# A change to a kernel

A Trainium2 kernel in raw Bass. Each change is traced through the code before it is run; then its result is given, and at the end why.

## The inputs

From the reference program:

~~~python
kernel_name = 'mk_conv_attn_hybrid_d2_conv_nchw256_r4_00a84d'
~~~

The reference program's inputs, by name, type and shape:

~~~text
x: float32 [4, 64, 16, 16]
L0_conv_Wg: float32 [32, 64]
L0_conv_bg: float32 [32]
L0_conv_Wt: float32 [32, 64]
L0_conv_bt: float32 [32]
L0_conv_Wp: float32 [32, 64]
L0_conv_bp: float32 [32]
L0_conv_Wo: float32 [64, 32]
L0_conv_bo: float32 [64]
L1_attn_W_attn: float32 [64, 192]
L1_attn_W_proj: float32 [64, 64]
L1_ffn_Wr: float32 [64, 8]
L1_ffn_br: float32 [8]
L1_ffn_W1: float32 [8, 64, 64]
L1_ffn_b1: float32 [8, 64]
L1_ffn_g1: float32 [8, 64]
L1_ffn_be1: float32 [8, 64]
L1_ffn_m1: float32 [8, 64]
L1_ffn_v1: float32 [8, 64]
L1_ffn_W2: float32 [8, 64, 64]
L1_ffn_b2: float32 [8, 64]
L1_ffn_g2: float32 [8, 64]
L1_ffn_be2: float32 [8, 64]
L1_ffn_m2: float32 [8, 64]
L1_ffn_v2: float32 [8, 64]
L1_ffn_Wo: float32 [8, 64, 64]
L1_ffn_bo: float32 [8, 64]
~~~

## The kernel

This version passes the check below. Parts that the changes do not touch are left out, as marked.

~~~python
from contextlib import ExitStack
import numpy as np
import concourse.bass as bass
from concourse import mybir
F32 = mybir.dt.float32
F32R = mybir.dt.float32r
BF16 = mybir.dt.bfloat16
ALU = mybir.AluOpType
ACT = mybir.ActivationFunctionType
X = mybir.AxisListType.X
P = 128
MASKED = -3.0e38
EPS_LN = 1e-5
EPS_BN = 1e-3
SHAPES = dict(B=4, C=64, CI=32, E=8)
ROWS = {"conv": SHAPES["C"] + 1}
ROLE_THETA, ROLE_PHI, ROLE_Q, ROLE_K = range(4)
PACKS = {
    "conv": (("th4", 256), ("vx", 129), ("g", 65), ("woT", 64)),
    "ident": (("ident", 128), ("roles", 4), ("experts", 8)),
    "attn": (("qk", 256), ("v", 64), ("proj", 64), ("causal", 128), ("bn", 40)),
    "ffn": (("w1", 512), ("w2", 512), ("wo", 256), ("wr", 8), ("br", 8), ("bo", 128)),
}
def columns(pack):
    at, start = {}, 0
    for name, n in PACKS[pack]:
        at[name] = slice(start, start + n)
        start += n
    return at, start
def laid_out(inputs):
    w = {n: np.asarray(inputs[n]) for n in inputs}
    C, CI, E = SHAPES["C"], SHAPES["CI"], SHAPES["E"]
# ... lines 33 to 37 left out
    B, N = w["x"].shape[0], w["x"].shape[2] * w["x"].shape[3]
# ... lines 39 to 45 left out
    e = np.arange(E)
    v["experts"][:] = p[:, None] % E == np.where(e // 2 % 2, e ^ 1, e)
    v = packs["conv"][1]
    for i, n in enumerate("tp"):
# ... lines 50 to 65 left out
    v["proj"][0:C, :] = w["L1_attn_W_proj"]
    v["causal"][:] = np.where(p[None, :] > p[:, None], MASKED, 0.0)
    for i in range(2):
        for j, n in enumerate(("g", "b", "m", "v", "be")):
# ... lines 70 to 88 left out
def conv_attention_moe(nc, a):
    B, C, H, W = a["out"].shape
    N = H * W
    CI, E = SHAPES["CI"], SHAPES["E"]
    NB = N // P
    HEADS, HS = 4, C // 4
    PAIRS = E * C // P
    assert (B, C, N, CI, NB, E, PAIRS) == (4, 64, 256, 32, 2, 8, 4)
    SB = 2
    HW = 2 * HS
    CX = 2 * C + 1
    with ExitStack() as ctx:
        def sb(name, shape, dt=F32):
            return ctx.enter_context(nc.sbuf_tensor(name, shape, dt))
        def ps(name, shape):
            return ctx.enter_context(nc.psum_tensor(name, shape, F32))
        def sem(name):
            return ctx.enter_context(nc.semaphore(name))
# ... lines 107 to 126 left out
        causal_bf = sb("causal_bf", [P, P], BF16)
        ones_r = sb("ones_r", [P, P], F32R)
        ones_f = sb("ones_f", [P, P])
        bn_var = sb("bn_var", [P, 2, PAIRS])
# ... lines 131 to 139 left out
        def per_batch(name, shape, dt=F32):
            return [sb(f"{name}{b}", shape, dt) for b in range(B)]
        def two(name, shape, dt=F32):
            return [sb(f"{name}{i}", shape, dt) for i in range(2)] * (B // 2)
        x1 = sb("x1", [C + 1, B, N])
        f_tmp = per_batch("f_tmp", [P, 2, N], F32R)
        th_s = per_batch("th_s", [P, N], F32R)
        ph_s = per_batch("ph_s", [P, N], F32R)
        vx = per_batch("vx", [P, NB, CX])
        m1 = per_batch("m1", [P, NB])
        diag1 = per_batch("diag1", [P, NB, P], F32R)
        p1 = per_batch("p1", [P, NB, N])
        r1 = per_batch("r1", [P, NB])
        t1 = per_batch("t1", [P, NB, C])
# ... lines 154 to 179 left out
        gwT = sb("gwT", [2 * E, N], F32R)
        cw = sb("cw", [P, N])
        h2 = sb("h2", [P, PAIRS, B * N])
        o_sb = sb("o_sb", [P, B // SB, N])
        A = ps("A", [P, 3, 512])
        PR = [ps(f"PR{i}", [P, 512]) for i in range(2)]
        Q = [ps(f"Q{i}", [P, 512]) for i in range(2)]
        M = ps("M", [P, 512])
        sums = [A[:, 2, 0:N], M[:, N:2 * N]]
        pv1 = [A[:, (b + 1) % 2, 0:NB * (C + 1)].rearrange("p (n c) -> p n c", n=NB) for b in range(B)]
        vps = Q[0][:, 0:NB * C]
        pv2 = M[:, N:2 * N]
        uT = M[:, 0:N]
        yTps = M[0:C, N:2 * N]
        x_in = [sem(f"x_in{i}") for i in range(2)]
        conv_in, ident_in, attn_in, ffn_in, out_done = map(
            sem, ("conv_in", "ident_in", "attn_in", "ffn_in", "out_done"))
        warm_ok = sem("warm_ok")
        filled = sem("filled")
        v_const = sem("v_const")
        vx_w, vxw_ok = sem("vx_w"), sem("vxw_ok")
        bn_step, bn_pow, wr_ok, sel_ok = map(sem, ("bn_step", "bn_pow", "wr_ok", "sel_ok"))
        f_ps, vx_ps, f_rnd, f_split, vx_ok = map(sem, ("f_ps", "vx_ps", "f_rnd", "f_split", "vx_ok"))
        s1_ps, m1_ok, d1_ok, s1t_ps, p1_ok, pv1_ps, r1_ok, t1_ok = map(
            sem, ("s1_ps", "m1_ok", "d1_ok", "s1t_ps", "p1_ok", "pv1_ps", "r1_ok", "t1_ok"))
        for i, l in enumerate(ln):
            for n in ("stats", "aggr", "eps", "pow", "xs", "T", "TT"):
                l["s_" + n] = sem(f"ln{i}_s_{n}")
        q_ps, k_ps, v_ps, q_rnd, k_rnd, k_split, q_ok, k_ok, v_ok = map(
            sem, ("q_ps", "k_ps", "v_ps", "q_rnd", "k_rnd", "k_split", "q_ok", "k_ok", "v_ok"))
        s2a_ps, s2b_ps, m2_ok, d2a_ok, d2b_ok, s2t_ps, p2_ok = map(
            sem, ("s2a_ps", "s2b_ps", "m2_ok", "d2a_ok", "d2b_ok", "s2t_ps", "p2_ok"))
        pv2_ps, u_ok, uT_ps, r2_ok, y2_ok, yT_ps, y_ok, pj_ps, t2_ok = map(
            sem, ("pv2_ps", "u_ok", "uT_ps", "r2_ok", "y2_ok", "yT_ps", "y_ok", "pj_ps", "t2_ok"))
        rows_done = sem("rows_done")
        layer_ps, relu_ok = ([sem(f"{name}{s}") for s in range(3)] for name in ("layer_ps", "relu_ok"))
        aff_ok = [sem(f"aff_ok{s}") for s in range(2)]
        xsum_ok = sem("xsum_ok")
        g_ps, g_step, g_exp, g_ok, gT_ps, gT_ok, wb_ps, cw_ps, cw_ok = map(
            sem, ("g_ps", "g_step", "g_exp", "g_ok", "gT_ps", "gT_ok", "wb_ps", "cw_ps", "cw_ok"))
        gated, l3_ps, o_ok = map(sem, ("gated", "l3_ps", "o_ok"))
        FILL = {"loads": 10, 1: 1, 2: 1}
        CONV_STEPS = 4
        KEYS_ON_PE = 1
        ATTN_SLOT = {4: 4, 5: 5, 5.1: 5, 5.2: 5, 5.3: 5, 5.5: 6, 5.6: 6, 6: 7, 6.1: 7, 6.2: 7, 7: 8, 7.1: 8, 8: 9, 8.1: 9, 8.15: 9, 9.9: 10, 8.2: 9,
                     8.25: 9, 9: 10, 9.1: 10, 10: 11, 10.2: 11}
        FFN_SLOT = {11.0: 13, 11.1: 13, 11.2: 14, 11.3: 15, 12.0: 16, 12.1: 16, 12.2: 16, 12.3: 16, 13.0: 16}
        FFN_PIECES = {11.0: (0, 0, 0), 11.1: (0, 0, 1), 11.2: (0, 0, 2), 11.3: (0, 0, 3),
                      12.0: (0, 1, 0), 12.1: (0, 1, 1), 12.2: (0, 1, 2), 12.3: (0, 1, 3), 13.0: (1, 0, 0)}
        SLOTS = 1 + ATTN_SLOT[10] + 2 * (B - 1)
        def slot_of(step, b):
            if step in FFN_SLOT:
                return FFN_SLOT[step] if b == 0 else None
            if step in (0.9, 1):
                return b + 1 if (b < 2) == (step == 1) else None
            if step in (10, 10.2) and (b == 2) != (step == 10.2):
                return None
            if step in (8.15, 8.25, 9.9) and b < B - 1:
                return None
            if step < CONV_STEPS:
                return int(step) + b
            return ATTN_SLOT[step] + 2 * b
        def schedule(*order):
            for slot in range(SLOTS):
                for step in order:
                    for b in range(B):
                        if slot_of(step, b) == slot:
                            yield step, b
        def diagonal(engine, out, m):
            n = m.shape[1]
            return engine.tensor_tensor(out, neg_ident[:, :].unsqueeze(1).to_broadcast([P, n, P]),
                                        m.unsqueeze(2).to_broadcast([P, n, P]), ALU.mult)
        def own_columns(v2_b, start):
            return v2_b[:, :, :, start:start + HS]
        SETS = [(0, 1), (2,), (3,)]
        SCORE_BANKS = [A[:, i, :] for i in range(2)]
        LAYER_BANKS = {(0, 0): (PR, PR), (0, 1): (SCORE_BANKS, PR), (1, 0): (SCORE_BANKS, PR), (1, 1): (SCORE_BANKS, PR),
                       (2, 0): (Q, PR), (2, 1): (Q, PR)}
        AFFINE = {0: (1, 3), 1: (0, 1), 2: ()}
        def order_of(s, i, q):
            return 2 * PAIRS // 2 * (q // 2) + 2 * i + q % 2 if s == 2 else PAIRS * i + q
        def layer(s, i, q):
            return order_of(s, i, q), LAYER_BANKS[s, i][q // 2][q % 2][:, 0:len(SETS[s]) * N]
        def finished(s, i, q):
            if i and q in AFFINE[s]:
                return aff_ok[s], AFFINE[s].index(q) + 1
            if s == 2:
                return relu_ok[s], order_of(s, i, q) + 1
            return relu_ok[s], PAIRS * i + len([p for p in range(q + 1) if not (i and p in AFFINE[s])])
        def columns_of(s):
            return slice(SETS[s][0] * N, (SETS[s][-1] + 1) * N)
        block = ctx.enter_context(nc.Block())
        @block.sync
        def _(sp):
            sp.dma_start(x1[:, 0, :], a["x1"][:, 0, :]).then_inc(x_in[0], 16)
            sp.dma_start(x1[:, 1:B, :], a["x1"][:, 1:B, :]).then_inc(x_in[1], 16)
            sp.dma_start(packs["attn"][:, :], a["pack_attn"]).then_inc(attn_in, 16)
            sp.dma_start(packs["ffn"][:, :], a["pack_ffn"]).then_inc(ffn_in, 16)
            ov = a["out"].rearrange("(s t) c h w -> s (t c) (h w)", t=SB)
            for s in range(B // SB):
                sp.wait_ge(o_ok, s + 1)
                sp.dma_start(ov[s], o_sb[:, s, :]).then_inc(out_done, 16)
            sp.wait_ge(out_done, 16 * (B // SB))
        @block.gpsimd
        def _(pool):
            pool.memset(ones_f[:, :], 1.0).then_inc(filled, 1)
            pool.memset(half[:, :], -0.5).then_inc(filled, 1)
            for i in range(2):
                pool.memset(own_columns(v2[i], HS), 1.0).then_inc(filled, 1)
            def root(i, b):
                pool.wait_ge(ln[i]["s_eps"], b + 1)
                pool.tensor_tensor(ln[i]["rs"][b][:, :], ln[i]["var"][b][:, :], half[:, 0:NB],
                                   ALU.pow).then_inc(ln[i]["s_pow"], 1)
            for step, b in schedule(9, 6, 10, 10.2, 7, 3, 0.9, 1):
                if step in (0.9, 1):
                    if b == 0:
                        pool.wait_ge(v_const, 2)
                        pool.wait_ge(filled, 2)
                    pool.wait_ge(m1_ok, b + 1)
                    diagonal(pool, diag1[b][:, :, :], m1[b][:, :]).then_inc(d1_ok, 1)
                if step == 3:
                    root(0, b)
                if step == 7 and b == 0:
                    pool.wait_ge(bn_step, 1)
# ... lines 304 to 313 left out
                if step in (10, 10.2) and 0 < b < B - 1:
                    pool.wait_ge(ln[1]["s_TT"], b + 1)
                    if b > 1:
                        pool.wait_ge(xsum_ok, b - 1)
                    first = (x2T[:, 0, :] if b == 1 else xsum[b - 2][:, :])
                    pool.tensor_tensor(xsum[b - 1][:, :], first, x2T[:, b, :],
                                       ALU.add).then_inc(xsum_ok, 1)
        @block.scalar
        def _(act):
            act.dma_start(packs["conv"][:, :], a["pack_conv"]).then_inc(conv_in, 16)
            act.dma_start(packs["ident"][:, :], a["pack_ident"]).then_inc(ident_in, 16)
            def copy(out, in_):
                return act.activation(out, in_, ACT.Copy)
            act.wait_ge(vx_w, 1)
            copy(conv_vx[:, 0:C], Q[1][0:C + 1, 0:C]).then_inc(vxw_ok, 1)
            def relu(s, i, q):
                n, bank = layer(s, i, q)
                out = (h2 if i else h1)[:, q, columns_of(s)]
                act.wait_ge(layer_ps[s], n + 1)
                act.activation(out, bank, ACT.Relu, bias=bn_c[:, i, q:q + 1],
                               scale=bn_s[:, i, q:q + 1]).then_inc(relu_ok[s], 1)
            def xT_copy(i, b, out, bank):
                act.wait_ge(ln[i]["s_T"], b + 1)
                copy(out, bank[:, 0:N]).then_inc(ln[i]["s_TT"], 1)
            for step, b in schedule(8, 10.2, 11.3, 0, 0.1, 2, 5.1, 5.2, 10, 8.2, 5, 11.0, 11.1, 5.6, 7, 11.2, 12.0, 12.2, 4):
                if step == 0:
                    act.wait_ge(f_ps, b + 1)
                    copy(f_tmp[b][:, :, :], Q[b % 2][:, :].rearrange("p (t n) -> p t n", t=2)).then_inc(f_rnd, 1)
                if step == 0.1:
                    act.wait_ge(vx_ps, b + 1)
                    copy(vx[b][:, :, :], PR[0][:, 0:NB * CX].rearrange("p (n c) -> p n c", n=NB)).then_inc(vx_ok, 1)
                if step == 2:
                    act.wait_ge(s1t_ps, b + 1)
                    act.activation(p1[b][:, :, :], Q[(b + 1) % 2][:, :].rearrange("p (n i) -> p n i", n=NB),
                                   ACT.Exp).then_inc(p1_ok, 1)
                if step == 4:
                    xT_copy(0, b, xT[b][:, :], Q[1] if b else PR[1])
                if step == 5:
                    act.wait_ge(v_ps, b + 1)
                    act.wait_ge(filled, 3 + b % 2)
                    if b > 1:
                        act.wait_ge(pv2_ps, b - 1)
                    copy(own_columns(v2[b], 0), vps.rearrange("p (n h d) -> p n h d", n=NB, h=HEADS)).then_inc(v_ok, 1)
                if step == 5.1:
                    if b > 1:
                        act.wait_ge(q_ok, b - 1)
                    act.wait_ge(q_ps, b + 1)
                    copy(qk_tmp[b][:, 0, :], PR[0][:, :]).then_inc(q_rnd, 1)
                if step == 5.2:
                    if b > 1:
                        act.wait_ge(k_ok, b - 1)
                    act.wait_ge(k_ps, b + 1)
                    copy(qk_tmp[b][:, 1, :], PR[1][:, :]).then_inc(k_rnd, 1)
                if step == 5.6 and b < KEYS_ON_PE:
                    act.wait_ge(k_split, b + 1)
                    copy(k_s[b][:, :, :].rearrange("p g n -> p (g n)"), PR[1][:, :]).then_inc(k_ok, 1)
                if step == 7:
                    if b > 1:
# ... lines 372 to 409 left out
        def _(v):
            def mul_add(out, in0, scalar, in1):
                return v.scalar_tensor_tensor(out=out, in0=in0, scalar=scalar, in1=in1, op0=ALU.mult, op1=ALU.add)
            v.memset(warm[:, :], 0.0).then_inc(warm_ok, 1)
            v.memset(ones_r[:, :].bitcast(F32), 1.0).then_inc(v_const, 1)
            v.wait_ge(ident_in, 16)
            v.tensor_scalar(neg_ident[:, :], ident, -1.0, None, ALU.mult).then_inc(v_const, 1)
            v.tensor_copy(ident_bf[:, :], ident).then_inc(v_const, 1)
            v.tensor_scalar(minus_hi[:, :], ident, role[ROLE_K], None, ALU.mult).then_inc(v_const, 1)
            def mask_constant():
                v.wait_ge(attn_in, 16)
                v.tensor_copy(causal_bf[:, :], packs["attn.causal"]).then_inc(v_const, 1)
            def norm_parameters(part):
                g, bb, m, var, be = (bn[:, :, j, :] for j in range(5))
                if part == 0:
                    v.wait_ge(attn_in, 16)
                    v.tensor_scalar(bn_var[:, :, :], var, EPS_BN, None, ALU.add).then_inc(bn_step, 1)
                    v.tensor_tensor(bn_d[:, :, :], bb, m, ALU.subtract).then_inc(bn_step, 1)
                    return
                v.wait_ge(bn_pow, 1)
                v.tensor_tensor(bn_s[:, :, :], g, bn_rs[:, :, :], ALU.mult).then_inc(bn_step, 1)
# ... lines 431 to 434 left out
            def expert_weights():
                v.wait_ge(ffn_in, 16)
                v.tensor_copy(pair_sel[:, :, :], packs["ident.experts"][0:2 * E, :].unsqueeze(2).to_broadcast([2 * E, E, C]))\
                    .then_inc(sel_ok, 1)
                v.tensor_scalar(wr4[:, :], wr, 1.0 / B, None, ALU.mult).then_inc(wr_ok, 1)
            def layer_norm(i, b, t, ready):
                l = ln[i]
                v.wait_ge(ready, b + 1)
                for n in range(NB):
                    v.bn_stats(l["st"][b][:, n, :], t[:, n, :]).then_inc(l["s_stats"], 1)
                for n in range(NB):
                    v.wait_ge(l["s_stats"], NB * b + n + 1)
                    v.bn_aggr(l["mv"][b][:, n, :], l["st"][b][:, n, :]).then_inc(l["s_aggr"], 1)
                v.wait_ge(l["s_aggr"], NB * (b + 1))
                v.tensor_scalar(l["var"][b][:, :], l["mv"][b][:, :, 1], EPS_LN, None, ALU.add).then_inc(l["s_eps"], 1)
            def affine(s, i, q):
                n, bank = layer(s, i, q)
                v.wait_ge(layer_ps[s], n + 1)
                v.wait_ge(bn_step, 5)
                v.tensor_scalar(h2[:, q, columns_of(s)], bank, bn_s[:, i, q:q + 1], bn_c[:, i, q:q + 1], ALU.mult,
                                ALU.add).then_inc(aff_ok[s], 1)
            def normed(i, b, t):
                l = ln[i]
                v.wait_ge(l["s_pow"], b + 1)
                for n in range(NB):
                    v.tensor_scalar(l["xs"][b][:, n, :, :], t[:, n, :].unsqueeze(1).to_broadcast([P, 2, C]),
                                    l["mv"][b][:, n, 0:1], l["rs"][b][:, n:n + 1],
                                    ALU.subtract, ALU.mult).then_inc(l["s_xs"], 1)
            for step, b in schedule(6, 8.1, 6.1, 6.2, 0.9, 1, 3, 0, 5.1, 5.3, 3.1, 9, 12.1, 9.1, 12.3, 8, 7, 2):
                if step == 0:
                    v.wait_ge(f_rnd, b + 1)
                    for i, (out, r) in enumerate(((th_s, ROLE_THETA), (ph_s, ROLE_PHI))):
                        mul_add(out[b][:, :], f_tmp[b][:, i, :].bitcast(F32), role[r],
                                Q[b % 2][:, i * N:(i + 1) * N]).then_inc(f_split, 1)
                if step in (0.9, 1):
                    v.wait_ge(s1_ps, b + 1)
                    v.tensor_reduce(m1[b][:, :], A[:, b % 2, :].rearrange("p (n j) -> p n j", n=NB), X,
                                    ALU.max).then_inc(m1_ok, 1)
                if step == 2 and b == 0:
                    mask_constant()
                    norm_parameters(0)
                if step == 3:
                    v.wait_ge(pv1_ps, b + 1)
                    v.reciprocal(r1[b][:, :], pv1[b][:, :, C]).then_inc(r1_ok, 1)
                    v.wait_ge(r1_ok, b + 1)
                    v.wait_ge(vx_ok, b + 1)
                    for n in range(NB):
                        i = mul_add(t1[b][:, n, :], pv1[b][:, n, 0:C], r1[b][:, n:n + 1], vx[b][:, n, C + 1:CX])
                    i.then_inc(t1_ok, 1)
                    layer_norm(0, b, t1[b], t1_ok)
                if step == 3.1:
                    normed(0, b, t1[b])
                if step == 7 and b == 0:
                    expert_weights()
                if step == 8 and b == 0:
                    norm_parameters(1)
                if step == 5.1:
                    v.wait_ge(q_rnd, b + 1)
                    mul_add(q_s[b][:, :, :].rearrange("p g n -> p (g n)"), qk_tmp[b][:, 0, :].bitcast(F32),
                            role[ROLE_Q], PR[0][:, :]).then_inc(q_ok, 1)
                if step == 5.3 and b >= KEYS_ON_PE:
                    v.wait_ge(k_rnd, b + 1)
                    mul_add(k_s[b][:, :, :].rearrange("p g n -> p (g n)"), qk_tmp[b][:, 1, :].bitcast(F32),
                            role[ROLE_K], PR[1][:, :]).then_inc(k_ok, 1)
                if step == 6:
                    v.wait_ge(s2a_ps, b + 1)
# ... lines 501 to 550 left out
            for s in range(B // SB):
                for q in range(PAIRS):
# ... lines 553 to 557 left out
                    if q in AFFINE[s]:
                        v.scalar_tensor_tensor(out=h, in0=h, scalar=0.0, in1=gate, op0=ALU.max, op1=ALU.mult)\
                            .then_inc(gated, 1)
                    else:
                        v.tensor_tensor(h, h, gate, ALU.mult).then_inc(gated, 1)
            v.wait_ge(cw_ok, 1)
# ... lines 564 to 567 left out
        def _(pe):
            def mm(out, lhsT, rhs, start=True, stop=True, **k):
                return pe.matmul(out, lhsT, rhs, start=start, stop=stop, **k)
            def keep_busy(step, bank):
                for _ in range(FILL[step]):
                    mm(bank, warm[:, 0:P], warm[:, 0:bank.shape[-1]])
            pe.wait_ge(warm_ok, 1)
            keep_busy("loads", M[:, :])
            pe.wait_ge(conv_in, 16)
            mm(Q[1][0:C + 1, 0:C], conv_g, conv_woT).then_inc(vx_w, 1)
            logits = [M[:, n * E:(n + 1) * E] for n in range(NB)]
            def transposed(i, b, bank):
                pe.wait_ge(ln[i]["s_xs"], NB * (b + 1))
                for n in range(NB):
                    last = pe.transpose(bank[:, n * P:(n + 1) * P],
                                        ln[i]["xs"][b][:, n, :, :].rearrange("p t c -> p (t c)"), ident)
                last.then_inc(ln[i]["s_T"], 1)
            def residual(*batches):
                pe.wait_ge(t2_ok, batches[-1] + 1)
                for n in range(NB):
                    for b in batches:
                        side = (b % SB) * C
                        mm(sums[b // SB][side:side + C, n * P:(n + 1) * P], t2[b][:, n, :], ident, start=(n == 0),
                           stop=False)
            def first_layer(s, q):
                n, bank = layer(s, 0, q)
                if s == 0 and q > 1:
                    pe.wait_ge(*finished(0, 0, q - 2))
                elif s == 1:
                    pe.wait_ge(*finished(0, 1, q))
                elif s == 2 and q > 1:
                    pe.wait_ge(*finished(1, 1, q))
                copy = slice((q % 2) * C, (q % 2) * C + C)
                mm(bank, w1[copy, q * P:(q + 1) * P],
                   x2T[copy, :, :].rearrange("p b n -> p (b n)")[:, columns_of(s)]).then_inc(layer_ps[s], 1)
            def second_layer(s, q):
                pe.wait_ge(*finished(s, 0, q + 1))
                if s == 0 and q == 0:
                    pe.wait_ge(p2_ok, 2 * B)
                for pair in (q, q + 1):
                    bank = layer(s, 1, pair)[1]
                    for e in range(2):
                        rows = slice(e * C, e * C + C)
                        to = ((e + pair) % 2) * C
                        last = mm(bank[to:to + C, :], w2[rows, pair, to:to + C], h1[rows, pair, columns_of(s)])
                    last.then_inc(layer_ps[s], 1)
            for step, b in schedule(8, 10.2, 6, 8.1, 8.15, 0.9, 3, 0, 0.1, 1, 2, 2.1, 5.1, 5, 10, 8.2, 8.25, 11.0, 7, 7.1, 5.5, 9,
                                    11.2, 12.0, 12.2, 9.9, 4):
                if step == 0:
                    pe.wait_ge(x_in[min(b, 1)], 16)
                    if b == 1:
                        pe.wait_ge(vxw_ok, 1)
                    if b > 1:
                        pe.wait_ge(f_split, 2 * (b - 1))
                    if b > 2:
                        pe.wait_ge(p1_ok, b - 2)
                    for i in range(2):
                        last = mm(Q[b % 2][:, i * N:(i + 1) * N], conv_th4[:, i, :], x1[:, b, :])
                    last.then_inc(f_ps, 1)
                if step == 0.1:
                    if b == 0:
                        pe.wait_ge(vxw_ok, 1)
                    else:
                        pe.wait_ge(vx_ok, b)
                    for n in range(NB):
                        for t in range(2):
                            last = mm(PR[0][t * C:(t + 1) * C, n * CX:(n + 1) * CX],
                                      x1[:, b, n * P + t * C:n * P + (t + 1) * C], conv_vx)
                    last.then_inc(vx_ps, 1)
                if step in (0.9, 1):
                    if b > 1:
                        pe.wait_ge(m1_ok, b - 1)
                    if b > 2:
                        pe.wait_ge(t1_ok, b - 2)
                    if b == 0:
                        keep_busy(1, A[:, b % 2, :])
                    pe.wait_ge(f_split, 2 * (b + 1))
                    for n in range(NB):
                        last = mm(A[:, b % 2, n * N:(n + 1) * N], th_s[b][:, n * P:(n + 1) * P], ph_s[b][:, :])
                    last.then_inc(s1_ps, 1)
                if step == 2:
                    pe.wait_ge(f_split, 2 * min(b + 2, B))
                    if b == 0:
                        keep_busy(2, Q[(b + 1) % 2][:, :])
                    if b > 1:
                        pe.wait_ge(p1_ok, b - 1)
                    for n in range(NB):
                        mm(Q[(b + 1) % 2][:, n * N:(n + 1) * N], ph_s[b][:, n * P:(n + 1) * P], th_s[b][:, :],
                           start=(n == 0), stop=False)
                if step == 2.1:
                    pe.wait_ge(d1_ok, b + 1)
                    for n in range(NB):
                        last = mm(Q[(b + 1) % 2][:, n * N:(n + 1) * N], ones_r[:, :],
                                  diag1[b][:, :, :].rearrange("p n i -> p (n i)"), start=False, stop=(n == NB - 1))
                    last.then_inc(s1t_ps, 1)
                if step == 3:
                    pe.wait_ge(m1_ok, min(b + 2, B))
                    if b > 2:
                        pe.wait_ge(t1_ok, b - 1)
                    pe.wait_ge(p1_ok, b + 1)
                    pe.wait_ge(vx_ok, b + 1)
                    for i in range(NB):
                        for j in range(NB):
                            for t in range(2):
                                tokens = slice(i * P + t * C, i * P + (t + 1) * C)
                                last = mm(pv1[b][t * C:(t + 1) * C, i, :], p1[b][:, j, tokens], vx[b][:, j, 0:C + 1],
                                          start=(j == 0), stop=(j == NB - 1))
                    last.then_inc(pv1_ps, 1)
                if step == 4:
                    if b == 0:
                        pe.wait_ge(ident_in, 16)
                    else:
                        pe.wait_ge(p1_ok, B - 1)
                        pe.wait_ge(ln[0]["s_TT"], b)
                    transposed(0, b, Q[1] if b else PR[1])
                if step == 5:
                    pe.wait_ge(p1_ok, B)
                    if b > 2:
                        pe.wait_ge(t2_ok, b - 2)
                    for n in range(NB):
                        for t in range(2):
                            last = mm(vps[t * C:(t + 1) * C, n * C:(n + 1) * C],
                                      xT[b][0:C, n * P + t * C:n * P + (t + 1) * C], attn_v)
                    last.then_inc(v_ps, 1)
                if step == 5.1:
                    if b == 0:
                        pe.wait_ge(attn_in, 16)
                        pe.wait_ge(vx_ok, B)
                    else:
                        pe.wait_ge(q_ok, b)
                        pe.wait_ge(k_ok, b)
                    pe.wait_ge(ln[0]["s_TT"], b + 1)
                    for g in range(2):
                        for i in range(2):
                            copy = slice(i * C, i * C + C)
                            last = mm(PR[i][:, g * N:(g + 1) * N], attn_qk[copy, g * P:(g + 1) * P], xT[b][copy, :],
                                      start=(g == 0), stop=(g == 1))
                            if g == 1:
                                last.then_inc((q_ps, k_ps)[i], 1)
                if step == 5.5 and b < KEYS_ON_PE:
                    if b == 0:
                        pe.wait_ge(v_const, 5)
                    pe.wait_ge(k_rnd, b + 1)
                    mm(PR[1][:, :], minus_hi[:, :], qk_tmp[b][:, 1, :], start=False, skip_group_check=True)\
                        .then_inc(k_split, 1)
                def rows(s, h, cols):
                    return s[b][64 * (h % 2):64 * (h % 2) + 64, h // 2, cols]
                def scores(bank, t, g, left, right, left_cols, right_cols, start):
                    return mm(bank[:, g, :], rows(left, 2 * g + t, left_cols), rows(right, 2 * g + t, right_cols),
                              start=start, stop=False)
                def mask(out, left, right, heads, stop):
                    return mm(out, left[:, :], right[:, :].unsqueeze(1).to_broadcast([P, heads, P]), start=False,
                              stop=stop)
                first, second, both = slice(0, P), slice(P, N), slice(0, N)
                if step == 6:
                    if b > 0:
                        pe.wait_ge(p2_ok, 2 * b)
                    else:
                        pe.wait_ge(v_const, 5)
                        pe.wait_ge(t1_ok, B)
                    pe.wait_ge(q_ok, b + 1)
                    pe.wait_ge(k_ok, b + 1)
                    mixed = A[:, 0, :].rearrange("p (g t j) -> p t g j", g=2, t=2)
                    wide = [A[:, 1 + t, :].rearrange("p (g j) -> p g j", g=2) for t in range(2)]
                    scores(mixed[:, 0, :, :], 0, 0, q_s, k_s, first, first, True)
                    scores(wide[1], 1, 0, q_s, k_s, second, both, True)
                    scores(mixed[:, 0, :, :], 0, 1, q_s, k_s, first, first, False).then_inc(rows_done, 1)
                    scores(wide[1], 1, 1, q_s, k_s, second, both, False)
                    scores(wide[0], 0, 0, q_s, k_s, second, both, True)
# ... lines 737 to 760 left out
                if step == 7.1:
                    pe.wait_ge(d2a_ok, b + 1)
                    pe.wait_ge(d2b_ok, b + 1)
                    by_head = diag2[b][:, :, :, :].rearrange("p (g t) n i -> p t g (n i)", t=2)
                    for t in range(2):
                        last = mm(A[:, t, :].rearrange("p (g i) -> p g i", g=2), ones_r[:, :], by_head[:, t, :, :],
                                  start=False)
                        if t == 0:
                            last.then_inc(s2t_ps, 1)
                    mm(A[:, 2, :].rearrange("p (h i) -> p h i", h=HEADS), ones_r[:, :], diag2[b][:, :, 1, :],
                       start=False).then_inc(s2t_ps, 1)
                if step == 8:
                    pe.wait_ge(v_ok, b + 1)
                    if b > 0:
                        pe.wait_ge(y_ok, b)
                    for k, order in ((0, (0, 2, 1, 3)), (1, (0, 1, 2, 3))):
                        for h in order:
                            bank = 2 if k else h % 2
                            if h < 2:
                                pe.wait_ge(p2_ok, 2 * b + 1 + min(bank, 1))
                            weights = p2[b][:, 2, h * P:(h + 1) * P] if k else \
                                p2[b][:, bank, (h // 2) * N:(h // 2 + 1) * N]
                            last = mm(pv2[HW * h:HW * (h + 1), (second if k else both)], v2[b][:, k, h, :], weights,
                                      start=(k == 0), stop=(k == 1))
                    last.then_inc(pv2_ps, 1)
# ... lines 786 to 796 left out
                if step == 9:
                    pe.wait_ge(v_ok, min(b + 3, B))
                    if b > 0:
                        pe.wait_ge(t2_ok, b)
                    pe.wait_ge(y_ok, b + 1)
                    for n in range(NB):
                        for t in range(2):
                            last = mm(Q[0][t * C:(t + 1) * C, n * C:(n + 1) * C],
                                      yT[b][:, n * P + t * C:n * P + (t + 1) * C], attn_proj)
                    last.then_inc(pj_ps, 1)
                if step in (8.15, 8.25):
                    residual(int(step == 8.25))
                if step == 9.9:
                    pe.wait_ge(xsum_ok, B - 2)
                    pe.wait_ge(wr_ok, 1)
                    pe.wait_ge(y_ok, B)
                    for n in range(NB):
                        mm(logits[n], xsum[B - 3][0:C, n * P:(n + 1) * P], wr4[0:C, :], start=(n == 0), stop=False)
                        mm(logits[n], ones_f[0:1, :], br, start=False, stop=False)
                if step in (10, 10.2):
                    pe.wait_ge(p1_ok, B)
                    pe.wait_ge(ln[0]["s_TT"], B)
                    if b > 0:
# ... lines 820 to 823 left out
                if step in FFN_PIECES:
                    s, i, q = FFN_PIECES[step]
                    if i == 0:
# ... lines 827 to 831 left out
                        first_layer(s, q + 1)
                    else:
                        second_layer(s, q)
            def third_layer(s, q):
                pe.wait_ge(gated, PAIRS * s + q + 1)
                for t in range(SB):
                    b = SB * s + t
                    last = mm(sums[s][t * C:t * C + C, :], wo[:, q, :], h2[:, q, b * N:(b + 1) * N], start=False,
                              stop=(q == PAIRS - 1))
                if q == PAIRS - 1:
                    last.then_inc(l3_ps, 1)
# ... lines 843 to 864 left out
            for q in range(PAIRS):
                last = mm(A[:, q // 2, (q % 2) * N:(q % 2 + 1) * N],
                          pair_sel[:, 2 * q:2 * q + 2, :].rearrange("e t c -> e (t c)"), gwT[:, :])
                if q % 2:
                    last.then_inc(wb_ps, 1)
            mm(M[:, 0:N], bo, gwT[:, :].bitcast(F32)).then_inc(cw_ps, 1)
            second_layer(2, 0)
            first_layer(2, 2)
# ... lines 873 to 882 left out
def kernel(**inputs):
# ... lines 884 to 888 left out
    for name, v in laid_out(inputs).items():
        arrays[f"in_{name}_dram"] = v
        args[name] = nc.dram_tensor(f"in_{name}_dram", v.shape, _mybir.dt.from_np(v.dtype), kind="ExternalInput").ap()
    args["out"] = nc.dram_tensor("out_0_dram", inputs["x"].shape, _mybir.dt.float32, kind="ExternalOutput").ap()
# ... lines 893 to 896 left out
~~~

## The check

Each version is built for the chip and then run in the instruction-level simulator with its race detector on. The run must end, and the outputs must be finite and agree with the reference within bounds. A version can fail by a data race, a semaphore race, a deadlock, NaN or inf, wrong values, a read of memory that it has not written, or a refusal by the build. The simulator fills memory that was never written with NaN and refuses most reads of bytes that still belong to an earlier tile.

## Change 1, to the kernel above

~~~diff
--- before.py
+++ after.py
@@ -1,4 +1,5 @@
 from contextlib import ExitStack
+import itertools
 import numpy as np
 import concourse.bass as bass
 from concourse import mybir
@@ -186,7 +187,8 @@
         Q = [ps(f"Q{i}", [P, 512]) for i in range(2)]
         M = ps("M", [P, 512])
         sums = [A[:, 2, 0:N], M[:, N:2 * N]]
-        pv1 = [A[:, (b + 1) % 2, 0:NB * (C + 1)].rearrange("p (n c) -> p n c", n=NB) for b in range(B)]
+        pv1 = [bank[:, 0:NB * (C + 1)].rearrange("p (n c) -> p n c", n=NB) for bank in (PR[1], M, Q[1], M)]
+        s1t = [(A[:, 2, :], Q[0])[b % 2] for b in range(B)]
         vps = Q[0][:, 0:NB * C]
         pv2 = M[:, N:2 * N]
         uT = M[:, 0:N]
@@ -218,29 +220,28 @@
         g_ps, g_step, g_exp, g_ok, gT_ps, gT_ok, wb_ps, cw_ps, cw_ok = map(
             sem, ("g_ps", "g_step", "g_exp", "g_ok", "gT_ps", "gT_ok", "wb_ps", "cw_ps", "cw_ok"))
         gated, l3_ps, o_ok = map(sem, ("gated", "l3_ps", "o_ok"))
-        FILL = {"loads": 10, 1: 1, 2: 1}
-        CONV_STEPS = 4
+        FILL = {"loads": 10, 1: 1}
+        BATCH_OF = {2.8: 3, 3: 3, 3.05: 3, 3.1: 2, 3.15: 3}
         KEYS_ON_PE = 1
         ATTN_SLOT = {4: 4, 5: 5, 5.1: 5, 5.2: 5, 5.3: 5, 5.5: 6, 5.6: 6, 6: 7, 6.1: 7, 6.2: 7, 7: 8, 7.1: 8, 8: 9, 8.1: 9, 8.15: 9, 9.9: 10, 8.2: 9,
                      8.25: 9, 9: 10, 9.1: 10, 10: 11, 10.2: 11}
         FFN_SLOT = {11.0: 13, 11.1: 13, 11.2: 14, 11.3: 15, 12.0: 16, 12.1: 16, 12.2: 16, 12.3: 16, 13.0: 16}
         FFN_PIECES = {11.0: (0, 0, 0), 11.1: (0, 0, 1), 11.2: (0, 0, 2), 11.3: (0, 0, 3),
                       12.0: (0, 1, 0), 12.1: (0, 1, 1), 12.2: (0, 1, 2), 12.3: (0, 1, 3), 13.0: (1, 0, 0)}
+        FRONT_SLOTS = 7
         SLOTS = 1 + ATTN_SLOT[10] + 2 * (B - 1)
         def slot_of(step, b):
             if step in FFN_SLOT:
                 return FFN_SLOT[step] if b == 0 else None
-            if step in (0.9, 1):
-                return b + 1 if (b < 2) == (step == 1) else None
+            if step in BATCH_OF:
+                return FRONT_SLOTS if b == BATCH_OF[step] else None
             if step in (10, 10.2) and (b == 2) != (step == 10.2):
                 return None
             if step in (8.15, 8.25, 9.9) and b < B - 1:
                 return None
-            if step < CONV_STEPS:
-                return int(step) + b
             return ATTN_SLOT[step] + 2 * b
         def schedule(*order):
-            for slot in range(SLOTS):
+            for slot in range(FRONT_SLOTS, SLOTS):
                 for step in order:
                     for b in range(B):
                         if slot_of(step, b) == slot:
@@ -290,8 +291,9 @@
                 pool.wait_ge(ln[i]["s_eps"], b + 1)
                 pool.tensor_tensor(ln[i]["rs"][b][:, :], ln[i]["var"][b][:, :], half[:, 0:NB],
                                    ALU.pow).then_inc(ln[i]["s_pow"], 1)
-            for step, b in schedule(9, 6, 10, 10.2, 7, 3, 0.9, 1):
-                if step in (0.9, 1):
+            front = ((1, 0), (1, 1), (1, 2), (3, 0), (1, 3), (3, 1), (3, 2))
+            for step, b in itertools.chain(front, schedule(9, 6, 10, 10.2, 7, 3)):
+                if step == 1:
                     if b == 0:
                         pool.wait_ge(v_const, 2)
                         pool.wait_ge(filled, 2)
@@ -335,7 +337,9 @@
             def xT_copy(i, b, out, bank):
                 act.wait_ge(ln[i]["s_T"], b + 1)
                 copy(out, bank[:, 0:N]).then_inc(ln[i]["s_TT"], 1)
-            for step, b in schedule(8, 10.2, 11.3, 0, 0.1, 2, 5.1, 5.2, 10, 8.2, 5, 11.0, 11.1, 5.6, 7, 11.2, 12.0, 12.2, 4):
+            front = ((0, 0), (0.1, 0), (0, 1), (0.1, 1), (0, 2), (0.1, 2), (2, 0), (0, 3), (0.1, 3), (2, 1), (2, 2), (4, 0),
+                     (2, 3), (5.1, 0), (5.2, 0), (4, 1), (5.6, 0), (5, 0))
+            for step, b in itertools.chain(front, schedule(8, 10.2, 11.3, 5.1, 5.2, 10, 8.2, 5, 11.0, 11.1, 7, 11.2, 12.0, 12.2, 4)):
                 if step == 0:
                     act.wait_ge(f_ps, b + 1)
                     copy(f_tmp[b][:, :, :], Q[b % 2][:, :].rearrange("p (t n) -> p t n", t=2)).then_inc(f_rnd, 1)
@@ -344,7 +348,7 @@
                     copy(vx[b][:, :, :], PR[0][:, 0:NB * CX].rearrange("p (n c) -> p n c", n=NB)).then_inc(vx_ok, 1)
                 if step == 2:
                     act.wait_ge(s1t_ps, b + 1)
-                    act.activation(p1[b][:, :, :], Q[(b + 1) % 2][:, :].rearrange("p (n i) -> p n i", n=NB),
+                    act.activation(p1[b][:, :, :], s1t[b].rearrange("p (n i) -> p n i", n=NB),
                                    ACT.Exp).then_inc(p1_ok, 1)
                 if step == 4:
                     xT_copy(0, b, xT[b][:, :], Q[1] if b else PR[1])
@@ -460,13 +464,16 @@
                     v.tensor_scalar(l["xs"][b][:, n, :, :], t[:, n, :].unsqueeze(1).to_broadcast([P, 2, C]),
                                     l["mv"][b][:, n, 0:1], l["rs"][b][:, n:n + 1],
                                     ALU.subtract, ALU.mult).then_inc(l["s_xs"], 1)
-            for step, b in schedule(6, 8.1, 6.1, 6.2, 0.9, 1, 3, 0, 5.1, 5.3, 3.1, 9, 12.1, 9.1, 12.3, 8, 7, 2):
+            front = ((0, 0), (1, 0), (0, 1), (0, 2), (1, 1), (1, 2), (2, 0), (0, 3), (3, 0), (3.05, 0), (1, 3), (3.1, 0),
+                     (3, 1), (3.05, 1), (3, 2), (3.1, 1), (5.1, 0), (3, 3), (3.05, 2))
+            for step, b in itertools.chain(front, schedule(6, 8.1, 6.1, 6.2, 3.1, 5.1, 5.3, 3.05, 3.15, 9, 12.1, 9.1, 12.3, 8,
+                                                           7)):
                 if step == 0:
                     v.wait_ge(f_rnd, b + 1)
                     for i, (out, r) in enumerate(((th_s, ROLE_THETA), (ph_s, ROLE_PHI))):
                         mul_add(out[b][:, :], f_tmp[b][:, i, :].bitcast(F32), role[r],
                                 Q[b % 2][:, i * N:(i + 1) * N]).then_inc(f_split, 1)
-                if step in (0.9, 1):
+                if step == 1:
                     v.wait_ge(s1_ps, b + 1)
                     v.tensor_reduce(m1[b][:, :], A[:, b % 2, :].rearrange("p (n j) -> p n j", n=NB), X,
                                     ALU.max).then_inc(m1_ok, 1)
@@ -481,8 +488,9 @@
                     for n in range(NB):
                         i = mul_add(t1[b][:, n, :], pv1[b][:, n, 0:C], r1[b][:, n:n + 1], vx[b][:, n, C + 1:CX])
                     i.then_inc(t1_ok, 1)
+                if step == 3.05:
                     layer_norm(0, b, t1[b], t1_ok)
-                if step == 3.1:
+                if step in (3.1, 3.15):
                     normed(0, b, t1[b])
                 if step == 7 and b == 0:
                     expert_weights()
@@ -611,16 +619,17 @@
                         to = ((e + pair) % 2) * C
                         last = mm(bank[to:to + C, :], w2[rows, pair, to:to + C], h1[rows, pair, columns_of(s)])
                     last.then_inc(layer_ps[s], 1)
-            for step, b in schedule(8, 10.2, 6, 8.1, 8.15, 0.9, 3, 0, 0.1, 1, 2, 2.1, 5.1, 5, 10, 8.2, 8.25, 11.0, 7, 7.1, 5.5, 9,
-                                    11.2, 12.0, 12.2, 9.9, 4):
+            front = ((0, 0), (0.1, 0), (0, 1), (0.1, 1), (1, 0), (0, 2), (0.1, 2), (2, 0), (1, 1), (2.1, 0), (1, 2), (0, 3),
+                     (0.1, 3), (2, 1), (3, 0), (1, 3), (2.1, 1), (2, 2), (2.1, 2), (3, 1), (2, 3), (3, 2), (4, 0), (2.1, 3),
+                     (5.1, 0), (3, 3), (5, 0), (4, 1), (5.5, 0))
+            for step, b in itertools.chain(front, schedule(8, 10.2, 6, 8.1, 8.15, 5.1, 5, 10, 8.2, 8.25, 11.0, 7, 7.1, 9, 11.2,
+                                                           12.0, 12.2, 9.9, 4)):
                 if step == 0:
                     pe.wait_ge(x_in[min(b, 1)], 16)
                     if b == 1:
                         pe.wait_ge(vxw_ok, 1)
                     if b > 1:
                         pe.wait_ge(f_split, 2 * (b - 1))
-                    if b > 2:
-                        pe.wait_ge(p1_ok, b - 2)
                     for i in range(2):
                         last = mm(Q[b % 2][:, i * N:(i + 1) * N], conv_th4[:, i, :], x1[:, b, :])
                     last.then_inc(f_ps, 1)
@@ -634,11 +643,9 @@
                             last = mm(PR[0][t * C:(t + 1) * C, n * CX:(n + 1) * CX],
                                       x1[:, b, n * P + t * C:n * P + (t + 1) * C], conv_vx)
                     last.then_inc(vx_ps, 1)
-                if step in (0.9, 1):
+                if step == 1:
                     if b > 1:
                         pe.wait_ge(m1_ok, b - 1)
-                    if b > 2:
-                        pe.wait_ge(t1_ok, b - 2)
                     if b == 0:
                         keep_busy(1, A[:, b % 2, :])
                     pe.wait_ge(f_split, 2 * (b + 1))
@@ -646,24 +653,23 @@
                         last = mm(A[:, b % 2, n * N:(n + 1) * N], th_s[b][:, n * P:(n + 1) * P], ph_s[b][:, :])
                     last.then_inc(s1_ps, 1)
                 if step == 2:
-                    pe.wait_ge(f_split, 2 * min(b + 2, B))
-                    if b == 0:
-                        keep_busy(2, Q[(b + 1) % 2][:, :])
+                    pe.wait_ge(f_split, 2 * (3 if b == 1 else b + 1))
                     if b > 1:
                         pe.wait_ge(p1_ok, b - 1)
                     for n in range(NB):
-                        mm(Q[(b + 1) % 2][:, n * N:(n + 1) * N], ph_s[b][:, n * P:(n + 1) * P], th_s[b][:, :],
+                        mm(s1t[b][:, n * N:(n + 1) * N], ph_s[b][:, n * P:(n + 1) * P], th_s[b][:, :],
                            start=(n == 0), stop=False)
                 if step == 2.1:
                     pe.wait_ge(d1_ok, b + 1)
                     for n in range(NB):
-                        last = mm(Q[(b + 1) % 2][:, n * N:(n + 1) * N], ones_r[:, :],
+                        last = mm(s1t[b][:, n * N:(n + 1) * N], ones_r[:, :],
                                   diag1[b][:, :, :].rearrange("p n i -> p (n i)"), start=False, stop=(n == NB - 1))
                     last.then_inc(s1t_ps, 1)
                 if step == 3:
-                    pe.wait_ge(m1_ok, min(b + 2, B))
-                    if b > 2:
-                        pe.wait_ge(t1_ok, b - 1)
+                    if b == 2:
+                        pe.wait_ge(f_split, 2 * B)
+                    if b == 3:
+                        pe.wait_ge(t1_ok, 2)
                     pe.wait_ge(p1_ok, b + 1)
                     pe.wait_ge(vx_ok, b + 1)
                     for i in range(NB):
@@ -677,11 +683,14 @@
                     if b == 0:
                         pe.wait_ge(ident_in, 16)
                     else:
-                        pe.wait_ge(p1_ok, B - 1)
+                        pe.wait_ge(t1_ok, B - 1)
                         pe.wait_ge(ln[0]["s_TT"], b)
                     transposed(0, b, Q[1] if b else PR[1])
                 if step == 5:
-                    pe.wait_ge(p1_ok, B)
+                    if b == 0:
+                        pe.wait_ge(p1_ok, B)
+                    else:
+                        pe.wait_ge(v_ok, b)
                     if b > 2:
                         pe.wait_ge(t2_ok, b - 2)
                     for n in range(NB):
@@ -724,7 +733,8 @@
                         pe.wait_ge(p2_ok, 2 * b)
                     else:
                         pe.wait_ge(v_const, 5)
-                        pe.wait_ge(t1_ok, B)
+                        pe.wait_ge(m1_ok, B)
+                        pe.wait_ge(p1_ok, B - 1)
                     pe.wait_ge(q_ok, b + 1)
                     pe.wait_ge(k_ok, b + 1)
                     mixed = A[:, 0, :].rearrange("p (g t j) -> p t g j", g=2, t=2)
@@ -770,6 +780,8 @@
                     mm(A[:, 2, :].rearrange("p (h i) -> p h i", h=HEADS), ones_r[:, :], diag2[b][:, :, 1, :],
                        start=False).then_inc(s2t_ps, 1)
                 if step == 8:
+                    if b == 0:
+                        pe.wait_ge(t1_ok, B)
                     pe.wait_ge(v_ok, b + 1)
                     if b > 0:
                         pe.wait_ge(y_ok, b)
~~~

### Trace

1. The hunks in order:
   - `itertools` is imported.
   - `pv1` moves from A to PR1, M, Q1, M. `s1t` is new: A2, Q0, A2, Q0.
   - `FILL`, `BATCH_OF`, `FRONT_SLOTS` and `slot_of` change, and `schedule` starts at slot 7.
   - Pool, scalar, vector and PE each get a hand-written `front`.
   - `layer_norm` becomes step 3.05, and `normed` becomes 3.1/3.15.
   - PE waits on `p1_ok`, `t1_ok`, `f_split`, `m1_ok` and `v_ok` change in steps 0, 1, 2, 3, 4, 5, 6 and 8.

2. Coverage is checked first. Besides the conv steps and (5.3,0), slots below 7 held step 4 (b=0,1), steps 5, 5.1, 5.2 (b=0) and 5.5/5.6 (b=0).
   - All of these stand in the PE and scalar fronts; vector has (5.1,0). (5.3,0) does nothing, because `b >= KEYS_ON_PE` fails.
   - Pool has roots 0..2 in front, and `BATCH_OF[3]` gives (3,3) in slot 7.
   - Vector has layer_norm 0,1,2 in front and 3.05 for b=3. It has normed 0,1 in front, 3.1 for b=2 and 3.15 for b=3.
   - Vector's constants at (2,0) stay, so `v_const` reaches 5. Each item runs once.

3. Q banks in the PE front:
   - (0,1) writes Q1 after `vxw_ok`. (0,2) writes Q0 after `f_split` 2, which follows the scalar and vector reads of batch 0.
   - (0,3) writes Q1 after `f_split` 4. Its dropped `p1_ok` wait guarded s1t in Q1, which no longer lives there.
   - (2,1) writes Q0 and must follow the reads of f batch 2: its `f_split` value is 2*3=6, which covers that.
   - (2,3) writes Q0 after `p1_ok` 2.
   - (3,2) writes Q1 after `f_split` 8, so f batch 3 is read.
   - (4,1) writes Q1 after `t1_ok` 3, so pv1[2] is read. (5,0) writes Q0 after `p1_ok` 4.

4. A banks:
   - (1,2) waits `m1_ok` 1 and (1,3) waits `m1_ok` 2. The dropped `t1_ok` wait guarded pv1 in A, now gone.
   - (2,0) is A2's first writer; (2,2) waits `p1_ok` 1.
   - (6,0) rewrites A0, A1 and A2 with `m1_ok` 4 and `p1_ok` 3. Batch 3's exp reads Q0, so 3 suffices for A2.

5. PR banks. PR0 writes 0.1 wait `vx_ok` b.
   - (3,0) is PR1's first write.
   - Could (4,0) overwrite pv1[0] in PR1 before vector has read it? `transposed` waits `s_xs` 2; those increments follow `wait_ge(t1_ok, 1)` in vector's layer_norm, so the reads are over.
   - (5.1,0) waits `s_TT` 1 for PR1 and `vx_ok` 4 for PR0.
   - (5.5,0) adds to PR1 after `k_rnd` 1, and nothing starts a group in PR1 between.
   - (5.1,1) waits `q_ok` 1 and `k_ok` 1, the last readers.

6. M: the warm-up and (3,1) are both PE writes, in issue order. (3,3) waits `t1_ok` 2, so pv1[1] is consumed.
   - The next printed writer is step 8, whose new line `pe.wait_ge(t1_ok, B)` covers pv1[3]. Lines 737 to 760 are left out, so nothing is claimed about them.

7. Accumulation bits. The Trainium skill's PSUM page says a first matmul clears the whole bank's bits over its quadrants.
   - Between (2,0) and (2.1,0) PE writes only A1. Between (2,1) and (2.1,1) it writes PR1 and A1. (2,2) and (2.1,2) are adjacent. Between (2,3) and (2.1,3) it writes Q1 and PR1.
   - No open s1t group in A2 or Q0 is cleared. The pv1 pieces finish i=0 before i=1 starts.

8. Q0 in step 5: scalar now does (5.6,0) before (5,0), so `k_ok` no longer implies the v copy is finished. Is (5,1) then unguarded?
   - `pe.wait_ge(v_ok, b)` gives 1, after the Q0 read. For b=3, `v_ok` 3 and `t2_ok` 1 cover both v and the projection of batch 0.

9. Deadlock, vector's front against the others:
   - V(0,2) needs f_rnd 3, from PE(0,2) with f_split 2, already posted.
   - V(1,2) needs PE(2.1,0), hence pool (1,0) after m1_ok 1; then m1_ok 1 and f_split 6 are present.
   - V(0,3) needs scalar past (2,0), hence s1t_ps 1, already posted by PE(2.1,0).
   - V(3,0) needs PE(3,0) with p1_ok 1. V(1,3) needs f_split 8, posted.
   - V(3.1,0) needs s_pow 1: pool (3,0) sits before (1,3), after s_eps 1.
   - V(3,1) needs d1_ok 3 and p1_ok 2. V(3,2) needs p1_ok 3 from s1t_ps 3.
   - V(3.1,1) needs pool (1,3) with m1_ok 4, then root 1.
   - V(5.1,0) needs scalar (4,0), (2,3), (5.1,0). Those need PE(4,0) with s_xs 2, PE(2.1,3) with d1_ok 4, then PE(5.1,0) with s_TT 1; none waits on a later vector item.
   - V(3,3) needs PE(3,3) with t1_ok 2 and p1_ok 4. V(3.05,2) needs t1_ok 3.

10. The end of the front: scalar (4,1) needs PE(4,1) with s_xs 4 and t1_ok 3, both earlier on vector. Scalar (5.6,0) needs PE(5.5,0), which needs k_rnd 1 and v_const 5. Then (5,0) copies v.

11. Slot 7: PE(6,0) has q_ok 1 and k_ok 1. Vector runs 6, 6.1, 6.2, then normed batch 2 (root 2 is in pool's front), (5.1,1), (5.3,1), then 3.05 and 3.15 for b=3.
    - Pool's (6,0) precedes (3,3); vector's step 6 work stands before its 3.05, so root 3 follows s_eps 4. The bodies of pool's step 6 and vector's 6.1/6.2 are left out.
    - PE(4,2) in slot 8 needs s_xs 6, and PE(4,3) needs s_xs 8 and s_TT 3; both come. PE(8,0) needs t1_ok 4, already posted.

12. SBUF reads and semaphores: (2,b) waits f_split of at least 2(b+1) for th_s/ph_s. (3,b) waits p1_ok and vx_ok b+1. t1, p1, vx, diag1 are per batch.
    - `k_ok` has two producers, scalar for b=0 and vector after. Vector's (5.3,1) needs k_rnd 2, hence PE(5.1,1), which waited k_ok 1: ordered.
    - Whether `xs` is doubled or per batch is in left-out lines. Either way V(3.1,2) and V(3.15,3) follow s2a_ps 1, issued by PE after (4,0) and (4,1), and matmuls complete in program order.

13. Operands stay fp32 PSUM views within one bank: pv1 spans 130 columns, s1t 512. No space grows.

14. Every suspicion closes. The riskiest new access is pv1[3] in M against step 8's writes, closed by `pe.wait_ge(t1_ok, B)`; next is Q0 reuse, closed by `pe.wait_ge(v_ok, b)`. The forecast is a pass, with residual risk in the left-out lines.

Verdict before the run: it passes the check (chance of passing: 88 in 100).

### Result

The version passed the check.

## Why change 1 passed

A near version failed with a data race:

~~~text
PsumBankConflict: PSUM bank conflict (core 0): PE WRITE(Q0) and the earlier Activation READ(Q0) both use PSUM bank 5, partitions 0-31, and nothing orders them: the earlier instruction is Activation instruction #21 and engine PE is only synchronized with Activation instructions through #20.
Prior Instruction I-152 : ACT Activation wait:S[filled]>=3 out=[dt.float32@v20_set:[[256, 128], [32, 8], [1, 16]]] in=[dt.float32@Q0_set:[[512, 128], [1, 128]], 0, 1, 0] func=ActivationFunctionType.Copy  update:S[v_ok]++1
[cut]
~~~

From that version to this one:

~~~diff
--- before.py
+++ after.py
@@ -688,5 +688,8 @@
                     transposed(0, b, Q[1] if b else PR[1])
                 if step == 5:
-                    pe.wait_ge(p1_ok, B)
+                    if b == 0:
+                        pe.wait_ge(p1_ok, B)
+                    else:
+                        pe.wait_ge(v_ok, b)
                     if b > 2:
                         pe.wait_ge(t2_ok, b - 2)
~~~

The place that the near version broke is Q0 between batch 0's v copy and batch 1's v matmuls. Before the change, scalar ran (5,0) in slot 5 and (5.6,0) in slot 6. PE's (5.1,1) waits `k_ok` 1, which (5.6,0) raises, so (5,1) came after the copy. The new scalar front ends `(5.6, 0), (5, 0)`, so `k_ok` 1 now says nothing about the copy.

The near version had only `pe.wait_ge(p1_ok, B)` in step 5, already met for b=1. Its message blames Activation #21, with `wait:S[filled]>=3` and `update:S[v_ok]++1`. Counting two DMA starts, the `conv_vx` copy and 18 front items gives (5,0) as #21 and (5.6,0) as #20, exactly the last one PE was synchronized with. The PE writer is not named; it is likely (5,1), since step 9 waits on `v_ok`.

The version with `pe.wait_ge(v_ok, b)` waits for `v_ok` 1, raised by #21 itself. The deciding rule comes from the message, and the Trainium skill's PSUM page agrees: accesses by two engines to one bank and quadrant must be ordered, by bank rather than by address.

The trace in hindsight. Step 8 decided it: it saw that scalar's swap of (5.6,0) and (5,0) empties `k_ok` of its meaning for the v copy, and closed the gap with `pe.wait_ge(v_ok, b)`. The near run confirms that hazard. Steps 6, 11 and 12 rested partly on left-out lines (PE's 737 to 760, pool's step 6, vector's 6.1 and 6.2, the shape of `xs`). The pass settles these doubts for the simulator; behaviour on the chip was not run. Step 14 ranked pv1[3] in M above Q0 reuse; no run shows a version without `pe.wait_ge(t1_ok, B)`.

To carry over. When a change reorders two instructions on one engine, find every wait on the semaphore of the one that used to come second, and check whether that wait also protected a PSUM bank read by the one that used to come first.
